# A change to a kernel

A Trainium2 kernel in raw Bass. Each change is traced through the code before it is run; then its result is given, and at the end why.

## The inputs

From the reference program:

~~~python
kernel_name = 'mk_gnn_ffn_d4_gnn_r8_4c58d2'
~~~

The reference program's inputs, by name, type and shape:

~~~text
x: float32 [6250, 256]
src: int32 [100000]
dst: int32 [100000]
edge_attr_64: float32 [100000, 64]
node_vec1: float32 [6250, 1]
L0_gnn_ln_gamma: float32 [256]
L0_gnn_ln_beta: float32 [256]
L0_gnn_Wq: float32 [256, 256]
L0_gnn_bq: float32 [256]
L0_gnn_Wk: float32 [256, 256]
L0_gnn_bk: float32 [256]
L0_gnn_Wv: float32 [256, 256]
L0_gnn_bv: float32 [256]
L0_gnn_Wskip: float32 [256, 256]
L0_gnn_bskip: float32 [256]
L0_ffn_gamma: float32 [256]
L0_ffn_beta: float32 [256]
L0_ffn_Wr: float32 [256, 8]
L0_ffn_br: float32 [8]
L0_ffn_W1: float32 [8, 256, 512]
L0_ffn_b1: float32 [8, 512]
L0_ffn_W2: float32 [8, 512, 256]
L0_ffn_b2: float32 [8, 256]
L1_gnn_w0: float32 [256, 256]
L1_gnn_w1: float32 [256, 256]
L1_ffn_W_gat: float32 [256, 16]
L1_ffn_att_src: float32 [4, 4]
L1_ffn_att_dst: float32 [4, 4]
L1_ffn_b_gat: float32 [16]
L1_ffn_ln_gamma: float32 [16]
L1_ffn_ln_beta: float32 [16]
L1_ffn_W1: float32 [4, 256, 512]
L1_ffn_b1: float32 [4, 512]
L1_ffn_W2: float32 [4, 512, 256]
L1_ffn_b2: float32 [4, 256]
L1_ffn_edge_index: int32 [2, 131072]
L2_gnn_W_self: float32 [256, 256]
L2_gnn_W_func: float32 [256, 256]
L2_gnn_W_att: float32 [1, 576]
L2_ffn_router_w: float32 [8, 256]
L2_ffn_w1: float32 [8, 256, 256]
L2_ffn_b1: float32 [8, 256]
L2_ffn_w2: float32 [8, 256, 256]
L2_ffn_b2: float32 [8, 256]
L3_gnn_weight: float32 [256, 256]
L3_gnn_attn_l: float32 [4, 64]
L3_gnn_attn_r: float32 [4, 64]
L3_ffn_gate_w: float32 [256, 8]
L3_ffn_gate_b: float32 [8]
L3_ffn_w1: float32 [8, 256, 1024]
L3_ffn_b1: float32 [8, 1024]
L3_ffn_w2: float32 [8, 1024, 256]
L3_ffn_b2: float32 [8, 256]
~~~

## The kernel

This version passes the check below. Parts that the changes do not touch are left out, as marked.

~~~python
from contextlib import ExitStack
import concourse.bass as bass
from concourse import mybir
F32 = mybir.dt.float32
BF16 = mybir.dt.bfloat16
I32 = mybir.dt.int32
U32 = mybir.dt.uint32
ALU = mybir.AluOpType
ACT = mybir.ActivationFunctionType
AX = mybir.AxisListType
ds = bass.ds
P = 128
N = 6250
D = 256
DC = D // P
T = -(-N // P)
LAST = N - (T - 1) * P
Q = 4
EPS = 1e-5
GATHERED = 8
FAR = 1.0e30
class Phase:
    def __init__(self, nc, name):
        self.nc, self.name, self.ctx, self.sems = nc, name, ExitStack(), []
    def __enter__(self):
        return self
    def sb(self, name, shape, dt=F32):
        return self.ctx.enter_context(self.nc.sbuf_tensor(f"{self.name}_{name}", shape, dt))
    def ps(self, name, shape, dt=F32):
        return self.ctx.enter_context(self.nc.psum_tensor(f"{self.name}_{name}", shape, dt))
    def sem(self, name):
        s = self.ctx.enter_context(self.nc.semaphore(f"{self.name}_{name}"))
        self.sems.append(s)
        return s
    gathered = []
    def gathered_sem(self, slot):
        self.sems.append(self.gathered[slot])
        return self.gathered[slot]
# ... lines 39 to 50 left out
def steps(eng, n, stages, lead=4, tail=0, unroll=2, in_order=False):
# ... lines 52 to 70 left out
def wait_free(eng, sem, count, q, need=1):
    if not fixed(q) or count >= need:
        eng.wait_ge(sem, count)
def bc(ap, axis, shape):
    return ap.unsqueeze(axis).to_broadcast(shape)
# ... lines 76 to 79 left out
        made = ph.sem("made")
# ... lines 81 to 105 left out
        self.tiles = -(-(self.cols + T) // (2 * Q)) * 2 * Q
        self.quads = self.tiles // Q
# ... lines 108 to 112 left out
    def __init__(self, nc, ph, L, first, n, slots=(0, 1, 2, 3), unroll=4):
        used = [q for q in range(n) if q % unroll in slots]
        assert len(slots) <= 4 and first + len(used) <= L.quads and unroll in (2, 4)
        self.L, self.first, self.n, self.slots, self.unroll = L, first, n, slots, unroll
        self.uses = [len([q for q in used if q % unroll == s]) for s in slots]
        self.rec = ph.sb("moved", [P, len(slots), 5 * Q], I32)
        self.fetched = [ph.sem(f"fetched{k}") for k in range(len(slots))]
        self.stored = [ph.gathered_sem(4 + k) for k in range(len(slots))]
        self.taken = ph.sem("move_taken")
# ... lines 122 to 135 left out
        self.bound = pool.to_reg(P * self.L.tiles - 1)
# ... lines 137 to 149 left out
    def run(self, block, with_sp=True):
        if with_sp:
            @block.sync
            def _(sp):
                steps(sp, self.n, [(0, self.fetch(sp))], unroll=self.unroll)
                self.fetched_all(sp)
        @block.gpsimd
        def _(pool):
            self.start(pool)
            steps(pool, self.n, [(0, self.move(pool))], unroll=self.unroll)
class Carrier:
    def __init__(self, nc, ph, parts):
        self.parts, self.quads = parts, sum(n for _, _, n in parts)
        self.rec = ph.sb("carried", [P, self.quads, 5 * Q], I32)
        self.fetched = ph.sem("records_fetched")
        self.stored = [ph.gathered_sem(4 + k) for k in range(4)]
        self.taken = ph.sem("records_taken")
    def fetch(self, sp):
        at = 0
        for L, first, n in self.parts:
# ... lines 170 to 173 left out
    def landed(self, sp):
        for k in range(4):
            uses = len(range(k, self.quads, 4))
            if uses:
                sp.wait_ge(self.stored[k], 16 * Q * uses)
# ... lines 179 to 191 left out
    def run(self, block, with_sp=True):
        if with_sp:
            @block.sync
            def _(sp):
                self.fetch(sp)
                self.landed(sp)
        @block.gpsimd
        def _(pool):
            self.start(pool)
            self.move(pool, 0, self.quads)
class Unmoved:
    def __init__(self, lists):
        self.lists, self.next = lists, [0] * len(lists)
    def take(self, quads):
        parts = []
        for k, L in enumerate(self.lists):
# ... lines 208 to 213 left out
    def moved(self, L):
        return self.next[self.lists.index(L)] == L.columns
def make_edges(nc, ctx, L, extra=False):
    sb = lambda n, s, dt: ctx.enter_context(nc.sbuf_tensor(f"{L.name}_{n}", s, dt))
    L.src = sb("src", [P, L.tiles], I32)
    L.dst = sb("dst", [P, L.tiles], F32)
    L.extra = sb("extra", [P, L.tiles], F32) if extra else None
    L.block = sb("block", [1, L.tiles], I32)
# ... lines 222 to 224 left out
        loaded = ph.sem("loaded")
        with nc.Block() as block:
            @block.sync
            def _(sp):
                sp.dma_start(rec[:].rearrange("p t k -> p (t k)"),
                             L.dram.rearrange("(p t) k -> p (t k)", p=P)).then_inc(loaded, 16)
                sp.dma_start(L.block[:], L.block_d).then_inc(loaded, 16)
                sp.wait_ge(loaded, 32)
# ... lines 233 to 240 left out
def count_edges(nc, core, L, src_d, dst_d, attr_d=None, watt_d=None, beside=None, clear=None):
    C, K, TE = L.cols, L.chunk, L.tiles
    G = C // K
# ... lines 244 to 248 left out
    with Phase(nc, f"count_{L.name}") as ph:
        carrier = Carrier(nc, ph, beside) if beside else None
        cq = -(-C // Q)
        W = cq * Q
        src = ph.sb("src", [P, W], I32)
        dst = ph.sb("dst", [P, W], I32)
        di = ph.sb("di", [P, W], I32)
        buck = ph.sb("buck", [P, W])
        far = ph.sb("far", [P, W])
# ... lines 258 to 262 left out
        quads = lambda ap: ap.rearrange("p (c j) -> p c j", j=Q)
        FT = TE // 8
        fill = ph.sb("fill", [P, FT, 4], I32)
        NB = 4
        oh = ph.sb("oh", [P, NB, C], BF16)
        at = ph.sb("at", [P, NB, C])
        same = ph.sb("same", [P, 2, G, K])
        groups = ph.sb("groups", [P, T, G + 1])
        before = ph.sb("before", [P, T, G + 1])
        keep = ph.sb("keep", [P, T, G + 1])
        base = ph.sb("base", [P, T])
# ... lines 274 to 284 left out
        block_sb = ph.sb("block", [1, TE], I32)
# ... lines 286 to 290 left out
        listed, filled, d, placed, tot, colsum, colend, blksum, slots, nothing, written, attr_in = [
            ph.sem(n) for n in ("listed", "filled", "dve", "placed", "tot", "colsum", "colend", "blksum", "slots",
                                "nothing", "written", "attr_in")]
# ... lines 294 to 308 left out
        with nc.Block() as block:
# ... lines 310 to 347 left out
            def _(dve):
# ... lines 349 to 411 left out
                for k in range(T):
                    if k >= NB:
                        dve.wait_ge(summed, k - NB + 1)
                    dve.scalar_tensor_tensor(out=by_group(at[:, k % NB, :]), in0=by_group(buck[:, 0:C]),
                                             scalar=float(k), in1=bc(before[:, k, 0:G], 2, [P, G, K]),
                                             op0=ALU.is_equal, op1=ALU.mult).then_inc(looked, 1)
# ... lines 418 to 448 left out
            def _(pe):
# ... lines 450 to 453 left out
                for k in range(T):
                    pe.wait_ge(looked, k + 1)
                    for h in range(2):
                        ins = pe.matmul(place[:, h, 0:C // 2], core.ident[:],
                                        at[:, k % NB, h * (C // 2):(h + 1) * (C // 2)],
# ... lines 459 to 466 left out
                ins.then_inc(blksum, 1)
            @block.gpsimd
            def _(pool):
                pool.iota(slot_i[:], pattern=[[1, TE]], base=0, channel_multiplier=0).then_inc(slots, 1)
                if attr_d is not None:
                    pool.wait_ge(attr_in, 16)
                    for q in range(NA):
                        par = q % AB
                        pool.wait_ge(att_sem[par], 16 * parts_in * (q // AB + 1))
                        pool.tensor_tensor(attr[:, par], attr[:, par], bc(w3[:], 1, [P, AC, 64]), ALU.mult
                                           ).then_inc(weighed, 1)
                if carrier:
# ... lines 479 to 493 stand in the diff
        self.mark(ins)
        self.eng.wait_ge(self.sem, self.first + self.k)
def copy_f(dve, out, in_):
    return dve.tensor_scalar(out, in_, 1.0, None, ALU.mult)
def rows_of(table, t, a=0, b=None):
    return table[ds(t * P, P), a:(table.shape[1] if b is None else b)]
def statistics(nc, core, inp, name, beside=None):
    with Phase(nc, name) as ph:
        st = ph.sb("st", [P, T, 6])
        half = ph.sb("half", [P, T])
        mean = ph.sb("mean", [P, T])
# ... lines 505 to 508 left out
        with nc.Block() as block:
# ... lines 510 to 538 left out
            def _(act):
                act.wait_ge(own2, 8)
                act.activation(sq[:], ve[:], ACT.Sqrt).then_inc(sq_ready, 1)
def normalize(nc, core, out, name, add=True, beside=None):
    with Phase(nc, name) as ph:
        z_ready = ph.sem("z_ready")
        carrier = Carrier(nc, ph, beside) if beside else None
        with nc.Block() as block:
# ... lines 547 to 549 left out
            def _(act):
                def scale(t, par):
                    act.activation(out[:, ds(t, 1), :].rearrange("p o d -> p (o d)"),
                                   core.x[:, ds(t, 1), :].rearrange("p o d -> p (o d)"), ACT.Identity,
                                   bias=core.nmean[:, ds(t, 1)], scale=core.rstd[:, ds(t, 1)]).then_inc(z_ready, 1)
                steps(act, T, [(0, scale)])
# ... lines 556 to 567 left out
        got, turned, copied = [ph.sem(n) for n in ("got", "turned", "copied")]
        pieces = []
        for k, (dst, w) in enumerate(parts):
# ... lines 571 to 574 left out
            def _(sp):
                for k, dst, w, r0, n in pieces:
                    sp.dma_start(raw[0:n, k, :], w[r0:r0 + n, :]).then_inc(got, 16)
# ... lines 578 to 596 left out
def project(nc, core, name, inp, nout, w_loads, w_sb=None, bias_loads=(), affine=None, add_to_x=False,
            stores=(), keep_z=None, to_sbuf=(), att=(), att_loads=(), beside=None):
    with Phase(nc, name) as ph:
        carrier = Carrier(nc, ph, beside) if beside else None
        W = w_sb if w_sb is not None else ph.sb("w", [P, DC, nout])
# ... lines 602 to 608 left out
        bias = ph.sb("bias", [P, nout]) if bias_loads else None
# ... lines 610 to 612 left out
        (loaded, z_raw, aff, z_ready, turned, zt_ready, out_done, evac, own_att, sbuf_done, xadd) = [
            ph.sem(n) for n in ("loaded", "z_raw", "affine", "z_ready", "turned", "zt_ready", "out_done", "evac",
                                "own_att", "sbuf_done", "xadd")]
        st = [ph.sem("stored0"), ph.sem("stored1")]
# ... lines 617 to 742 left out
G4 = 4
S8 = 8
def gather_quad(pool, table, ix, rows, sem, bound):
    for j in range(Q):
        pool.indirect_dma_start(rows[:, j, :], None, table, bass.IndirectOffsetOnAxis(ap=ix[:, j:j + 1], axis=0),
                                bounds_check=bound, oob_is_err=False).then_inc(sem, 16)
def blocks_of(nc, engine, L, q, tiles=Q):
    _, vals = nc.values_load_multi_w_load_instructions(L.block[0:1, ds(q * tiles, tiles)], engines=(engine,),
                                                       min_val=0, max_val=T - 1,
                                                       skip_runtime_bounds_check_because="made below T on chip")
    return vals
def edge_max(nc, core, L, name, heads, table, width, val, best, queries=None, extra=None, kept=None,
             beside=None, along=None, s_out=None):
    H, W, dot = heads, width, queries is not None
    R = table.shape[1] if along is not None else W
    with Phase(nc, name) as ph:
        ix = ph.sb("ix", [P, G4, Q], I32)
        rows = ph.sb("rows", [P, G4, Q, R])
        laid = [ph.sem(f"laid{k}") for k in range(G4)] if along is not None else None
        parts = ph.sb("parts", [P, 2, P], BF16)
        rem = ph.sb("rem", [P, 2, Q * H])
        far = ph.sb("far", [P, G4, Q, P], BF16)
        pt = ph.sb("pt", [P, 2, P], BF16)
        sel = ph.sb("sel", [P, Q * H, P], BF16)
        top = ph.sb("top", [P, Q, H])
        ptp = ph.ps("ptp", [P, P], BF16)
        mx = ph.ps("mx", [P, 4, 512])
# ... lines 770 to 774 left out
        got = [ph.gathered_sem(k) for k in range(G4)]
        s4 = ph.sb("s4", [P, S8, Q, P], BF16)
        s_stored = [ph.sem(f"s_stored{k}") for k in range(S8)] if s_out is not None else None
        minus_far = ph.sb("minus_far", [P, 1])
        if dot:
            st = ph.sb("st", [P, 2, Q, P])
            prod = ph.sb("prod", [P, Q, W])
            stp = ph.ps("stp", [P, Q, P], BF16)
# ... lines 783 to 788 left out
                def lay(q, slot):
                    sp.wait_ge(got[slot], (q - slot) * (16 * Q // G4) + 16 * Q)
                    sp.dma_start(along[:, ds(q * Q, Q), :], rows[:, slot, :, W:R]).then_inc(laid[slot], 16)
# ... lines 792 to 830 left out
                def index(q, slot):
                    wait_free(act, got[slot % G4], (q - slot % G4) * (16 * Q // G4), q)
                    act.copy(ix[:, slot % G4, :], L.src[:, ds(q * Q, Q)]).then_inc(ix_ready, 1)
                def copy_st(q, slot):
                    act.wait_ge(st_turned, q + 1)
                    wait_free(act, q_done, q - 1, q)
                    act.copy(st[:, slot % 2], stp[:]).then_inc(st_ready, 1)
                def copy_pt(q, slot):
                    act.wait_ge(pt_turned, q + 1)
                    wait_free(act, mx_done, (q - 1) * Q, q)
                    act.copy(pt[:, slot % 2, :], ptp[:]).then_inc(pt_ready, 1)
                def exclude(q, slot):
                    act.wait_ge(s_ready, q + 1)
                    wait_free(act, mx_done, (q - 3) * Q, q)
                    act.activation(far[:, slot % G4], s4[:, slot], ACT.Identity, bias=minus_far[:],
                                   scale=FAR).then_inc(far_ready, 1)
# ... lines 847 to 866 left out
                def turn_parts(q, slot):
                    pe.wait_ge(parts_own, (q + 1) * 5)
                    wait_free(pe, pt_ready, q, q)
                    pe.transpose(ptp[:], parts[:, slot % 2, :],
                                 core.ident_b[:]).then_inc(pt_turned, 1)
# ... lines 872 to 967 left out
def edge_sum(nc, core, L, name, acc, width, table=None, heads=0, val=None, ma=None, slope=None,
             scale=1.0, along=None, beside=None, fold=False):
    H, W = heads, width
    HA = H * (2 if slope is not None else 1)
    R = W + H
    with Phase(nc, name) as ph:
        ix = ph.sb("ix", [P, G4, Q], I32)
        assert not fold or (H == 1 and along is not None)
        rows = ph.sb("rows", [P, G4, Q, R if fold else W])
        s4 = ph.sb("s4", [P, G4 if H else S8, Q, P])
        one_set = ph.sem("one_set")
        o = ph.ps("o", [P, Q, 512])
        (ix_ready, taken, s_ready, out_done, acc_own, rows_used) = [ph.sem(n) for n in (
            "ix_ready", "taken", "s_ready", "out_done", "acc_own", "rows_used")]
# ... lines 982 to 989 left out
            st = ph.sb("st", [P, 2, Q, P], BF16)
            wr = ph.sb("weighted", [P, 2, Q, H if fold else R])
            me = ph.sb("me", [P, 2, Q, HA])
# ... lines 993 to 995 left out
            stp = ph.ps("stp", [P, 2, 2 * Q, P], BF16)
            mep = ph.ps("mep", [P, 2, 512])
# ... lines 998 to 1003 left out
        with nc.Block() as block:
# ... lines 1005 to 1036 left out
                def index(q, slot):
                    wait_free(act, got[slot % G4], (q - slot % G4) * (16 * Q // G4), q)
                    act.copy(ix[:, slot % G4, :], L.src[:, ds(q * Q, Q)]).then_inc(ix_ready, 1)
                def copy_st(q, slot):
                    act.wait_ge(st_turned, q + 1)
                    wait_free(act, me_done, q - 1, q)
                    act.copy(st[:, slot % 2], stp[:, slot % 2, 0:Q]).then_inc(st_ready, 1)
# ... lines 1044 to 1108 left out
            def _(dve):
                if H:
                    oe = Own(dve, e_own, e_per)
# ... lines 1112 to 1117 left out
                    hi, mid, lo = (ma_parts[:, :, k, :] for k in range(3))
# ... lines 1119 to 1123 left out
                    if fold:
                        dve.memset(rows[:, :, :, W:R], 1.0).then_inc(one_set, 1)
                def onehot(q, slot):
                    if H:
                        wait_free(dve, st_turned, q - 7, q)
                        wait_free(dve, wide_ready, q - 7, q)
                    else:
                        wait_free(dve, out_done, (q - 7) * Q, q)
                    dve.tensor_tensor((s4b if H else s4)[:, slot], bc(core.row[:], 1, [P, Q, P]),
                                      bc(L.dst[:, ds(q * Q, Q)], 2, [P, Q, P]), ALU.is_equal).then_inc(s_ready, 1)
                def exponent(q, slot):
                    if slope is None:
                        yield
                    dve.wait_ge(me_done, q + 1)
                    wait_free(dve, ex_ready, q - 1, q)
                    oe.at(q)
                    eb, mb, v = e[:, slot % 2], me[:, slot % 2], val[:, ds(q * Q, Q), :]
# ... lines 1141 to 1143 left out
                    oe.wait()
                    if slope is None:
                        oe.mark(dve.tensor_tensor(eb, v, mb, ALU.subtract))
                    else:
                        oe.mark(dve.tensor_tensor(eb, v, mb[:, :, H:], ALU.add))
                        yield
                        oe.wait()
# ... lines 1151 to 1153 left out
                        oe.wait()
                        oe.mark(dve.tensor_tensor(eb, eb, mb[:, :, 0:H], ALU.subtract))
                def weigh(q, slot):
                    yield
                    dve.wait_ge(ex_ready, q + 1)
                    dve.wait_ge(got[slot % G4], (q - slot % G4) * (per_quad // G4) + per_quad)
                    src = rows[:, slot % G4]
                    r = wr[:, slot % 2]
                    c = W // H
                    by_head = lambda ap: ap.rearrange("p q (h c) -> p q h c", h=H)
                    dve.tensor_tensor(by_head(r[:, :, 0:W]), by_head(src), bc(r[:, :, W:R], 3, [P, Q, H, c]),
                                      ALU.mult).then_inc(rows_used, 1)
                def add(q, slot):
                    b = blocks_of(nc, mybir.EngineType.DVE, L, q)
                    for j in range(Q):
                        dve.wait_ge(out_done, q * Q + (j + 1))
                        wait_free(dve, acc_own, q * Q + j, q)
                        a = acc[:, ds(b[j], 1), :]
                        dve.tensor_tensor(a, a, o[:, j, 0:R].unsqueeze(1), ALU.add).then_inc(acc_own, 1)
                        yield
                if H:
                    steps(dve, n, [(0, onehot), (2, exponent)] + [(4, weigh)] * (not fold)
# ... lines 1176 to 1181 stand in the diff
        tb = ph.sb("tb", [P, 2, table.shape[1]]) if table is not None else None
        v = ph.sb("v", [P, 2, D])
        den = ph.sb("den", [P, T, 2 * heads]) if heads else None
        has = ph.sb("has", [P, T, 2]) if select else None
        got = [ph.sem("got0"), ph.sem("got1")]
        own, pre = ph.sem("own"), ph.sem("pre")
        per = 1 + 2 * (heads > 0) + 2 * select
        carrier = Carrier(nc, ph, beside) if beside else None
        with nc.Block() as block:
            if carrier:
                carrier.run(block, with_sp=table is None)
            if table is not None:
                @block.sync
                def _(sp):
                    if carrier:
                        carrier.fetch(sp)
                    def load(t, par):
                        wait_free(sp, own, (t - 1) * per, t)
                        sp.dma_start(tb[:, par, :], rows_of(table, t)).then_inc(got[par], 16)
                    steps(sp, T, [(0, load)])
# ... lines 1202 to 1204 left out
            def _(dve):
# ... lines 1206 to 1214 left out
                def tile(t, par):
# ... lines 1216 to 1218 left out
                    if heads:
                        c = W // heads
                        wait_free(dve, own, t * per - per, t)
# ... lines 1222 to 1224 left out
                        dve.wait_ge(got[par], (t - par) * 8 + 16)
                        own_part = tb[:, par, D:2 * D] if select else tb[:, par, 0:D]
# ... lines 1227 to 1235 left out
class Core:
    def __init__(self, nc, ctx):
        sb = lambda n, s, dt=F32: ctx.enter_context(nc.sbuf_tensor(n, s, dt))
# ... lines 1239 to 1242 left out
        self.row = sb("row", [P, P])
        self.part = sb("part", [P, 1])
        self.ident_b = sb("ident_b", [P, P], BF16)
        self.ident4_b = sb("ident4_b", [P, 4, P], BF16)
        Phase.gathered = [ctx.enter_context(nc.semaphore(f"gathered{k}")) for k in range(GATHERED)]
# ... lines 1248 to 1251 left out
        zeroed, got = ph.sem("zeroed"), ph.sem("got")
        with nc.Block() as block:
            @block.vector
            def _(dve):
                dve.memset(core.x[:, T - 1, :], 0.0).then_inc(zeroed, 1)
            @block.sync
            def _(sp):
                sp.dma_start(core.x[:, 0:T - 1, :], x[0:(T - 1) * P, :].rearrange("(t p) d -> p t d", p=P)).then_inc(got, 16)
                sp.wait_ge(zeroed, 1)
                sp.dma_start(core.x[0:LAST, T - 1, :], x[(T - 1) * P:N, :]).then_inc(got, 16)
                sp.wait_ge(got, 32)
# ... lines 1263 to 1267 left out
            def _(sp):
                sp.dma_start(out[0:(T - 1) * P, :].rearrange("(t p) d -> p t d", p=P), core.x[:, 0:T - 1, :]).then_inc(stored, 16)
                sp.dma_start(out[(T - 1) * P:N, :], core.x[0:LAST, T - 1, :]).then_inc(stored, 16)
                sp.wait_ge(stored, 32)
def fill(nc, name, items):
    with Phase(nc, name) as ph:
        with nc.Block() as block:
            @block.vector
            def _(dve):
                for ap, v in items:
                    dve.memset(ap, v)
def layer0_gnn(nc, core, main, unmoved, w):
    pairs = nc.dram_tensor("pairs", [T * P, 2 * D], F32).ap()
    along = nc.dram_tensor("along", [P, main.tiles, D], F32).ap()
    skip = nc.dram_tensor("skip", [T * P, D], F32).ap()
    with ExitStack() as ctx:
        sb = lambda n, s, dt=F32: ctx.enter_context(nc.sbuf_tensor(n, s, dt))
        acc = sb("l0_acc", [P, T, D + 4])
# ... lines 1286 to 1299 left out
        best = sb("l0_best", [P, T, 4])
        score = sb("l0_score", [P, main.tiles, 4])
# ... lines 1302 to 1317 left out
        sb = lambda n, s, dt=F32: ctx.enter_context(nc.sbuf_tensor(f"{name}_{n}", s, dt))
# ... lines 1319 to 1356 left out
                def _(sp):
                    carrier.fetch(sp)
                    carrier.landed(sp)
            @block.gpsimd
            def _(pool):
                pool.iota(run_i[:], pattern=[[1, runs]], base=0, channel_multiplier=0).then_inc(numbered, 1)
                if carrier:
                    carrier.start(pool)
                    carrier.move(pool, 0, carrier.quads)
# ... lines 1366 to 1374 left out
            def _(pe):
                pe.wait_ge(ranked, 1)
                pe.matmul(pre[:], core.tri[:], flat(both[:]), start=True, stop=True)
                pe.matmul(totp[:], core.ones[:], flat(both[:]), start=True, stop=True).then_inc(counted, 1)
# ... lines 1379 to 1471 left out
            def _(sp):
                for g in range(G4):
                    sp.wait_ge(put[g], 16 * K * len(range(g, T, G4)))
            @block.scalar
            def _(act):
                def stage(t, slot):
                    wait_free(act, put[slot], (t - slot) * (16 * K // G4), t)
                    act.copy(ix[:, slot, :], R.put[:, ds(t, 1), :].rearrange("p o k -> p (o k)"))
                    act.copy(rows[:, slot, :], z[:, ds(t, 1), :].rearrange("p o d -> p (o d)")).then_inc(staged, 1)
                steps(act, T, [(0, stage)], unroll=G4)
# ... lines 1482 to 1630 left out
            def _(act):
                def stage(t, slot):
                    wait_free(act, got[slot], (t - slot) * (16 * K // G4), t)
                    act.copy(ix[:, slot, :], R.take[:, ds(t, 1), :].rearrange("p o k -> p (o k)")).then_inc(staged, 1)
                steps(act, T, [(0, stage)], unroll=G4)
# ... lines 1636 to 1681 left out
def mixture(nc, core, name, logits, mode, k, z, w1, b1, w2, b2, act_fn, capacity=None, beside=(None, None)):
    with ExitStack() as ctx:
        R = Routing(nc, ctx, name, w1.shape[0], k)
# ... lines 1685 to 1720 left out
def layer3_ffn(nc, core, w):
    E = w["w1"].shape[0]
# ... lines 1723 to 1731 left out
def gat_self(nc, core, acc, ma, own_rows):
    H, C = 4, 4
# ... lines 1734 to 1752 left out
            def _(act):
                act.wait_ge(ready, 1)
                act.activation(flat(ex[:]), flat(ex[:]), ACT.Exp).then_inc(done, 1)
def gat_sum(nc, core, L, acc, kept, ma, s_in, slope):
    H, W = 4, 16
    HA, R, B = 2 * H, W + H, 8
# ... lines 1759 to 1780 left out
            def _(sp):
                def load(q, slot):
                    wait_free(sp, out_done, q - 7, q)
                    sp.dma_start(s8[:, slot], s_in[:, ds(q * B, B), :]).then_inc(s_loaded[slot], 16)
                steps(sp, n, [(0, load)], unroll=S8, lead=8)
# ... lines 1786 to 1813 left out
                def copy_st(q, slot):
                    act.wait_ge(st_turned, q + 1)
                    wait_free(act, me_done, q - 1, q)
                    act.copy(st[:, slot % 2], stp[:, slot % 2]).then_inc(st_ready, 1)
                def expo(q, slot):
                    act.wait_ge(e_own, (q + 1) * 4)
                    wait_free(act, parts_own, (q - 1) * 2, q)
                    act.activation(wr[:, slot % 2, :, W:R], e[:, slot % 2], ACT.Exp).then_inc(ex_ready, 1)
# ... lines 1822 to 1894 left out
def gat_scores(nc, core, acc, scores, w):
    H, C = 4, 4
# ... lines 1897 to 1909 left out
            def _(sp):
                for k, a in enumerate((w["b_gat"], w["ln_gamma"], w["ln_beta"])):
                    sp.dma_start(cst[:, k, :], a.rearrange("(o n) -> o n", o=1).to_broadcast([P, F])
                                 ).then_inc(loaded, 16)
# ... lines 1914 to 1945 left out
            def _(act):
                act.wait_ge(own, 13)
                act.activation(root[:], var[:], ACT.Sqrt).then_inc(rooted, 1)
def layer1_ffn(nc, core, gat, unmoved, w):
    HE = 16
    table = nc.dram_tensor("gat_table", [T * P, 4 + HE], F32).ap()
    onehots = nc.dram_tensor("gat_onehots", [P, gat.tiles, P], BF16).ap()
    with ExitStack() as ctx:
# ... lines 1954 to 1956 left out
        ma = sb("gat_ma", [P, T, 8])
        acc = sb("gat_acc", [P, T, HE + 4])
        own_rows = sb("gat_own", [P, T, 4 + HE])
        statistics(nc, core, core.x, "gat_stat", beside=unmoved.take(3))
        with nc.sbuf_tensor("gat_kept", [P, gat.tiles, 4 + HE], F32) as kept:
            project(nc, core, "gat_proj", core.x, HE, [(0, w["W_gat"])],
                    stores=[(table, "out", 0, HE, 4), (table, a_src, 0, 4, 0)],
                    to_sbuf=[(own_rows[:, :, 4:], 0)],
                    att=[(a_src, 0, 4, 4), (ma[:, :, 4:], 0, 4, 4)],
                    att_loads=[(0, w["att_src"].rearrange("(o h) e -> o (h e)", o=1)),
                               (1, w["att_dst"].rearrange("(o h) e -> o (h e)", o=1))],
                    beside=unmoved.take(gat.columns))
            assert unmoved.moved(gat)
            with ExitStack() as c4:
                make_edges(nc, c4, gat)
                load_edges(nc, gat)
                copy_all(nc, "gat_copy", [(ma[:, :, 0:4], a_src[:]), (own_rows[:, :, 0:4], a_src[:])])
                edge_max(nc, core, gat, "gat_max", 4, table, 4 + HE, kept[:, :, 0:4], ma[:, :, 0:4], kept=kept,
                         s_out=onehots)
                gat_self(nc, core, acc, ma, own_rows)
                gat_sum(nc, core, gat, acc, kept, ma, onehots, 0.2)
        gat_scores(nc, core, acc, scores, w)
        with nc.sbuf_tensor("gat_z", [P, T, D], F32) as z:
            normalize(nc, core, z, "gat_norm", add=False)
            mixture(nc, core, "m1", scores, "top", 2, z, w["W1"], w["b1"], w["W2"], w["b2"], ACT.Gelu)
def copy_all(nc, name, pairs):
    with Phase(nc, name) as ph:
        with nc.Block() as block:
            @block.vector
            def _(dve):
# ... lines 1987 to 2013 stand in the diff
    table = nc.dram_tensor("l3_table", [T * P, D + 4], F32).ap()
    left = nc.dram_tensor("l3_left", [T * P, 4], F32).ap()
    with ExitStack() as ctx:
        sb = lambda n, s, dt=F32: ctx.enter_context(nc.sbuf_tensor(n, s, dt))
        al = sb("l3_al", [P, T, H])
        ar = sb("l3_ar", [P, T, H])
        statistics(nc, core, core.x, "l3_stat")
        project(nc, core, "l3_proj", core.x, D, [(0, w["weight"])],
                stores=[(table, "out", 0, D, 0), (left, al, 0, H, 0), (table, ar, 0, H, D)],
                att=[(al, 0, H, C), (ar, 0, H, C)],
                att_loads=[(0, w["attn_l"].rearrange("(o h) e -> o (h e)", o=1)),
                           (1, w["attn_r"].rearrange("(o h) e -> o (h e)", o=1))])
        with Phase(nc, "l3_mix") as ph:
            idx = ph.sb("idx", [P, T, 2], I32)
            ix = ph.sb("ix", [P, G4, 2], I32)
            rows = ph.sb("rows", [P, G4, D + 4])
# ... lines 2030 to 2035 left out
            zeroed, listed, staged, taken, kept, own, ready, done, mix = [ph.sem(n) for n in (
                "zeroed", "listed", "staged", "taken", "kept", "own", "ready", "done", "mix")]
            got = [ph.gathered_sem(k) for k in range(G4)]
            with nc.Block() as block:
# ... lines 2040 to 2049 left out
                def _(act):
                    act.wait_ge(listed, 64)
                    def stage(t, slot):
                        wait_free(act, got[slot], (t - slot) * 8, t)
# ... lines 2054 to 2057 left out
                    act.activation(alpha[:].rearrange("p t h -> p (t h)"), alpha[:].rearrange("p t h -> p (t h)"),
                                   ACT.Exp).then_inc(done, 1)
                @block.gpsimd
                def _(pool):
                    bound = pool.to_reg(N - 1)
                    def gather(t, slot):
                        wait_free(pool, kept, t - 3, t)
                        pool.wait_ge(staged, t + 1)
                        pool.sem_inc(taken, 1)
                        pool.indirect_dma_start(rows[:, slot, :], None, table,
                                                bass.IndirectOffsetOnAxis(ap=ix[:, slot, 0:1], axis=0),
                                                bounds_check=bound, oob_is_err=False).then_inc(got[slot], 16)
                        pool.indirect_dma_start(lrow[:, slot, :], None, left,
                                                bass.IndirectOffsetOnAxis(ap=ix[:, slot, 1:2], axis=0),
                                                bounds_check=bound, oob_is_err=False).then_inc(got[slot], 16)
# ... lines 2073 to 2107 left out
def gnn_stack_kernel(nc, a, out):
    w = [{k[len(p):]: v for k, v in a.items() if k.startswith(p)} for p in LAYERS]
    E = a["src"].shape[0]
# ... lines 2111 to 2156 left out
~~~

## The check

Each version is built for the chip and then run in the instruction-level simulator with its race detector on. The run must end, and the outputs must be finite and agree with the reference within bounds. A version can fail by a data race, a semaphore race, a deadlock, NaN or inf, wrong values, a read of memory that it has not written, or a refusal by the build. The simulator fills memory that was never written with NaN and refuses most reads of bytes that still belong to an earlier tile. The race detector takes semaphore waits and drains, with what follows from them, as order. Queue order serves between TensorE's matmuls and transposes, except in the row-tile case below; on another engine it does not order a compute instruction's write after an earlier compute instruction's read, whatever the distance. It also counts as data races, when nothing orders them, two engines on one PSUM bank and 32-partition quadrant, reads included; two matmuls from different row tiles of one tiling mode into one bank and quadrant; and two Pool instructions in which different Q7 cores both read or both write the same 16 partitions, the cores being counted from each operand's start partition. A wait on an engine's compute instruction covers its earlier compute instructions. Most reads of SBUF or PSUM bytes last written under another tensor's name are refused, padding included.

## Change 1, to the kernel above

~~~diff
--- before.py
+++ after.py
@@ -479,15 +479,15 @@
                     carrier.start(pool)
                     carrier.move(pool, 0, carrier.quads)
 class Own:
-    def __init__(self, eng, sem, per, base=0):
-        self.eng, self.sem, self.per, self.base = eng, sem, per, base
+    def __init__(self, eng, sem, per, base=0, most=None):
+        self.eng, self.sem, self.per, self.base, self.most = eng, sem, per, base, most or per
     def at(self, q):
         self.first, self.k = q * self.per + self.base, 0
         return self
     def mark(self, ins):
         self.k += 1
         ins.then_inc(self.sem, 1)
-        assert self.k <= self.per
+        assert self.k <= self.most
     def wait(self):
         self.eng.wait_ge(self.sem, self.first + self.k)
     def then(self, ins):
@@ -1176,6 +1176,275 @@
                           + [(7 if fold else 6, add)], unroll=S8, lead=8)
                 else:
                     steps(dve, n, [(0, onehot), (3, add)], unroll=S8, lead=8)
+def edge_softmax(nc, core, L, name, table, along, acc, val, zd, slope):
+    n, U, CH, W, G = L.quads, 24, 8, D, 3
+    R = W + 1
+    assert n % CH == 0 and U == CH * G
+    with Phase(nc, name) as ph:
+        ix = ph.sb("ix", [P, G4, Q], I32)
+        rows = ph.sb("rows", [P, G4, Q, table.shape[1]])
+        s4 = ph.sb("s4", [P, U, Q, P], BF16)
+        parts = ph.sb("parts", [P, 2, P], BF16)
+        rem = ph.sb("rem", [P, 2, Q])
+        far = ph.sb("far", [P, G4, Q, P], BF16)
+        pt = ph.sb("pt", [P, 2, P], BF16)
+        sel = ph.sb("sel", [P, Q, P], BF16)
+        minus_far = ph.sb("minus_far", [P, 1])
+        top = ph.sb("top", [P, Q])
+        best = ph.sb("best", [P, T, 1])
+        now = ph.sb("now", [P, G, T, 2])
+        now_parts = ph.sb("now_parts", [P, G, T, 3, 2], BF16)
+        now_rest = ph.sb("now_rest", [P, T, 2])
+        drop = ph.sb("drop", [P, G])
+        fade = ph.sb("fade", [P, G])
+        laid_rows = ph.sb("laid_rows", [P, G4, Q, R])
+        st = ph.sb("st", [P, 2, Q, P], BF16)
+        me = ph.sb("me", [P, 2, Q, 2])
+        e = ph.sb("e", [P, 2, Q, 1])
+        ex = ph.sb("ex", [P, 2, Q, 1])
+        ws = ph.sb("ws", [P, G4, Q, P])
+        o = ph.ps("o", [P, Q, 512])
+        mx = ph.ps("mx", [P, 2, 512])
+        stp = ph.ps("stp", [P, 2, Q, P], BF16)
+        both = ph.ps("both", [P, 512])
+        ptp = both[:, 0:P // 2].bitcast(BF16)
+        mep = both[:, P // 2:P // 2 + 2 * Q * 6].rearrange("p (s k) -> p s k", s=2)
+        (made, ix_ready, taken, val_ready, parts_own, far_ready, pt_turned, pt_ready, mx_done, top_own, upd_own,
+         s_ready, refreshed, fade_ready, faded, st_turned, st_ready, me_done, e_own, ex_ready, ws_ready, out_done,
+         acc_own, begun) = [ph.sem(k) for k in (
+             "made", "ix_ready", "taken", "val_ready", "parts_own", "far_ready", "pt_turned", "pt_ready", "mx_done",
+             "top_own", "upd_own", "s_ready", "refreshed", "fade_ready", "faded", "st_turned", "st_ready", "me_done",
+             "e_own", "ex_ready", "ws_ready", "out_done", "acc_own", "begun")]
+        got = [ph.gathered_sem(k) for k in range(G4)]
+        laid = [ph.sem(f"laid{k}") for k in range(G4)]
+        loaded = [ph.sem(f"loaded{k}") for k in range(G4)]
+        landed = lambda q, slot: (q - slot % G4) * (16 * Q // G4) + 16 * Q
+        moved = lambda q, slot: (q - slot % G4) * (16 // G4) + 16
+        with nc.Block() as block:
+            @block.sync
+            def _(sp):
+                def lay(q, slot):
+                    sp.wait_ge(got[slot], landed(q, slot))
+                    sp.dma_start(along[:, ds(q * Q, Q), :], rows[:, slot, :, 0:W]).then_inc(laid[slot], 16)
+                def load(q, slot):
+                    sp.wait_ge(laid[slot], moved(q, slot))
+                    wait_free(sp, out_done, (q - 3) * Q, q)
+                    sp.dma_start(laid_rows[:, slot, :, 0:W], along[:, ds(q * Q, Q), :]).then_inc(loaded[slot], 16)
+                steps(sp, n, [(16, load), (3, lay)], unroll=G4, lead=20)
+            @block.gpsimd
+            def _(pool):
+                pool.memset(minus_far[:], -FAR).then_inc(made, 1)
+                pool.memset(sel[:], 0.0).then_inc(made, 1)
+                for k in range(3):
+                    pool.wait_ge(made, k + 2)
+                    pool.affine_select(out=sel[:], in_=sel[:], compare_op=ALU.not_equal, fill=1.0,
+                                       base=-k * Q, pattern=[[-1, Q], [0, P]],
+                                       channel_multiplier=1).then_inc(made, 1)
+                bound = pool.to_reg(N - 1)
+                def gather(q, slot):
+                    wait_free(pool, val_ready, q - (G4 - 1), q)
+                    wait_free(pool, laid[slot], (q - slot) * (16 // G4), q, G4)
+                    pool.wait_ge(ix_ready, q + 1)
+                    pool.sem_inc(taken, 1)
+                    gather_quad(pool, table, ix[:, slot], rows[:, slot], got[slot], bound)
+                steps(pool, n, [(0, gather)], unroll=G4, lead=8)
+            @block.scalar
+            def _(act):
+                def index(q, slot):
+                    wait_free(act, got[slot % G4], (q - slot % G4) * (16 * Q // G4), q)
+                    act.copy(ix[:, slot % G4, :], L.src[:, ds(q * Q, Q)]).then_inc(ix_ready, 1)
+                def exclude(q, slot):
+                    act.wait_ge(s_ready, q + 1)
+                    wait_free(act, mx_done, (q - 3) * Q, q)
+                    act.activation(far[:, slot % G4], s4[:, slot], ACT.Identity, bias=minus_far[:],
+                                   scale=FAR).then_inc(far_ready, 1)
+                def copy_pt(q, slot):
+                    act.wait_ge(pt_turned, q + 1)
+                    wait_free(act, mx_done, (q - 1) * Q, q)
+                    act.copy(pt[:, slot % 2, :], ptp).then_inc(pt_ready, 1)
+                def fading(q, slot):
+                    if slot % CH == CH - 1:
+                        act.wait_ge(refreshed, q + 1)
+                        act.activation(fade[:, slot // CH:slot // CH + 1], drop[:, slot // CH:slot // CH + 1], ACT.Exp
+                                       ).then_inc(fade_ready, CH)
+                def copy_st(q, slot):
+                    act.wait_ge(st_turned, q + 1)
+                    wait_free(act, me_done, q - 1, q)
+                    act.copy(st[:, slot % 2], stp[:, slot % 2]).then_inc(st_ready, 1)
+                def expo(q, slot):
+                    act.wait_ge(e_own, (q + 1) * 4)
+                    wait_free(act, ws_ready, q - 1, q)
+                    act.activation(ex[:, slot % 2], e[:, slot % 2], ACT.Exp).then_inc(ex_ready, 1)
+                def weigh_s(q, slot):
+                    act.wait_ge(ex_ready, q + 1)
+                    wait_free(act, out_done, (q - 3) * Q, q)
+                    for j in range(Q):
+                        ins = act.activation(ws[:, slot % G4, j, :], s4[:, slot, j, :], ACT.Identity,
+                                             scale=ex[:, slot % 2, j, :])
+                    ins.then_inc(ws_ready, 1)
+                act.wait_ge(made, 1)
+                steps(act, n, [(0, index), (3, exclude), (5, copy_pt), (9, fading), (15, copy_st), (18, expo),
+                               (19, weigh_s)], unroll=U, lead=U)
+            @block.tensor
+            def _(pe):
+                pe.wait_ge(made, 5)
+                pe.wait_ge(begun, 5)
+                def turn_parts(q, slot):
+                    pe.wait_ge(parts_own, (q + 1) * 5)
+                    wait_free(pe, pt_ready, q, q)
+                    pe.transpose(ptp, parts[:, slot % 2, :], core.ident_b[:]).then_inc(pt_turned, 1)
+                def spread(q, slot):
+                    pe.wait_ge(pt_ready, q + 1)
+                    pe.wait_ge(far_ready, q + 1)
+                    wait_free(pe, top_own, q - 1, q)
+                    for j in range(Q):
+                        out = mx[:, slot % 2, j * P:(j + 1) * P]
+                        pe.matmul(out, far[:, slot % G4, j, :], core.ident_b[:], start=True, stop=False,
+                                  skip_group_check=True)
+                        pe.matmul(out, sel[:, j, :], pt[:, slot % 2, :], start=False, stop=True,
+                                  skip_group_check=True).then_inc(mx_done, 1)
+                def turn_s(q, slot):
+                    pe.wait_ge(s_ready, q + 1)
+                    wait_free(pe, st_ready, q - 1, q)
+                    for j in range(Q):
+                        ins = pe.transpose(stp[:, slot % 2, j, :], s4[:, slot, j, :], core.ident_b[:])
+                    ins.then_inc(st_turned, 1)
+                def maxima(q, slot):
+                    b = blocks_of(nc, mybir.EngineType.PE, L, q)
+                    pe.wait_ge(st_ready, q + 1)
+                    pe.wait_ge(refreshed, q + (CH - slot % CH))
+                    wait_free(pe, e_own, (q - 1) * 4, q)
+                    for j in range(Q):
+                        ins = pe.matmul(mep[:, slot % 2, j * 6:(j + 1) * 6], st[:, slot % 2, j, :],
+                                        now_parts[:, slot // CH, ds(b[j], 1)].rearrange("p o k h -> p (o k h)"),
+                                        start=True, stop=True)
+                    ins.then_inc(me_done, 1)
+                def collect(q, slot):
+                    pe.wait_ge(loaded[slot % G4], moved(q, slot))
+                    pe.wait_ge(ws_ready, q + 1)
+                    for j in range(Q):
+                        wait_free(pe, acc_own, q * Q + (j - Q + 1), q)
+                        pe.matmul(o[:, j, 0:R], ws[:, slot % G4, j, :], laid_rows[:, slot % G4, j, :],
+                                  start=True, stop=True).then_inc(out_done, 1)
+                steps(pe, n, [(20, collect), (16, maxima), (15, turn_s), (5, turn_parts), (6, spread)], unroll=U,
+                      lead=U, in_order=True)
+            @block.vector
+            def _(dve):
+                dve.memset(parts[:], 0.0).then_inc(begun, 1)
+                dve.memset(best[:], -FAR).then_inc(begun, 1)
+                dve.memset(now[:, :, :, 0:1], -FAR).then_inc(begun, 1)
+                dve.tensor_copy(now[:, :, :, 1:2], bc(zd, 1, [P, G, T, 1])).then_inc(begun, 1)
+                dve.memset(laid_rows[:, :, :, W:R], 1.0).then_inc(begun, 1)
+                dve.memset(acc[:], 0.0).then_inc(begun, 1)
+                dve.wait_ge(begun, 6)
+                op, oe, orf = Own(dve, parts_own, 5), Own(dve, e_own, 4), Own(dve, refreshed, 1, 1 - CH, CH)
+                def onehot(q, slot):
+                    wait_free(dve, ws_ready, q - (U - 1), q)
+                    dve.tensor_tensor(s4[:, slot], bc(core.row[:], 1, [P, Q, P]),
+                                      bc(L.dst[:, ds(q * Q, Q)], 2, [P, Q, P]), ALU.is_equal).then_inc(s_ready, 1)
+                def score(q, slot):
+                    dve.wait_ge(got[slot % G4], landed(q, slot))
+                    dve.tensor_tensor(val[:, ds(q * Q, Q), :], rows[:, slot % G4, :, W:W + 1],
+                                      L.extra[:, ds(q * Q, Q)].unsqueeze(2), ALU.add).then_inc(val_ready, 1)
+                    yield
+                def split(q, slot):
+                    dve.wait_ge(val_ready, q + 1)
+                    op.at(q)
+                    v = val[:, ds(q * Q, Q), :].rearrange("p q o -> p (q o)")
+                    hi, mid, lo = (parts[:, slot % 2, k * Q:(k + 1) * Q] for k in range(3))
+                    r = rem[:, slot % 2, :]
+                    wait_free(dve, pt_turned, q - 1, q)
+                    op.mark(copy_f(dve, hi, v))
+                    yield
+                    op.wait()
+                    op.mark(dve.tensor_tensor(r, v, hi, ALU.subtract))
+                    yield
+                    op.wait()
+                    op.mark(dve.tensor_copy(mid, r))
+                    yield
+                    op.wait()
+                    op.mark(dve.tensor_tensor(r, r, mid, ALU.subtract))
+                    yield
+                    op.wait()
+                    op.mark(dve.tensor_copy(lo, r))
+                def update(q, slot):
+                    b = blocks_of(nc, mybir.EngineType.DVE, L, q)
+                    wait_free(dve, upd_own, q * Q, q)
+                    dve.wait_ge(mx_done, q * Q + Q)
+                    dve.tensor_reduce(top[:], mx[:, slot % 2, :].rearrange("p (q k) -> p q k", q=Q), AX.X,
+                                      ALU.max).then_inc(top_own, 1)
+                    yield
+                    dve.wait_ge(top_own, q + 1)
+                    for j in range(Q):
+                        wait_free(dve, upd_own, q * Q + j, q)
+                        m = best[:, ds(b[j], 1), :]
+                        dve.tensor_tensor(m, m, top[:, j:j + 1].unsqueeze(1), ALU.max).then_inc(upd_own, 1)
+                        yield
+                def refresh(q, slot):
+                    if slot % CH < CH - 1:
+                        return
+                    g = slot // CH
+                    b = blocks_of(nc, mybir.EngineType.DVE, L, q - (CH - 1))
+                    dve.wait_ge(upd_own, (q + 1) * Q)
+                    wait_free(dve, me_done, q - (U - 1), q)
+                    orf.at(q)
+                    m = now[:, g, :, 0:1]
+                    hi, mid, lo = (now_parts[:, g, :, k, :] for k in range(3))
+                    orf.mark(dve.tensor_tensor(m, best[:], now[:, g, :, 1:2], ALU.add))
+                    yield
+                    orf.wait()
+                    orf.mark(dve.scalar_tensor_tensor(out=m, in0=m, scalar=slope, in1=m, op0=ALU.mult, op1=ALU.max))
+                    yield
+                    orf.wait()
+                    orf.mark(dve.tensor_copy(hi, now[:, g]))
+                    yield
+                    orf.wait()
+                    orf.mark(dve.tensor_tensor(now_rest[:], now[:, g], hi, ALU.subtract))
+                    yield
+                    orf.wait()
+                    orf.mark(dve.tensor_copy(mid, now_rest[:]))
+                    yield
+                    orf.wait()
+                    orf.mark(dve.tensor_tensor(now_rest[:], now_rest[:], mid, ALU.subtract))
+                    yield
+                    orf.wait()
+                    orf.mark(dve.tensor_copy(lo, now_rest[:]))
+                    orf.mark(dve.tensor_tensor(drop[:, g:g + 1].unsqueeze(1), now[:, (g + G - 1) % G, ds(b[0], 1), 0:1],
+                                               now[:, g, ds(b[0], 1), 0:1], ALU.subtract))
+                def exponent(q, slot):
+                    dve.wait_ge(me_done, q + 1)
+                    wait_free(dve, ex_ready, q - 1, q)
+                    oe.at(q)
+                    eb, mb, v = e[:, slot % 2], me[:, slot % 2], val[:, ds(q * Q, Q), :]
+                    oe.mark(dve.tensor_reduce(mb, mep[:, slot % 2, :].rearrange("p (q k h) -> p q h k", q=Q, k=3),
+                                              AX.X, ALU.add))
+                    yield
+                    oe.wait()
+                    oe.mark(dve.tensor_tensor(eb, v, mb[:, :, 1:2], ALU.add))
+                    yield
+                    oe.wait()
+                    oe.mark(dve.scalar_tensor_tensor(out=eb, in0=eb, scalar=slope, in1=eb, op0=ALU.mult, op1=ALU.max))
+                    yield
+                    oe.wait()
+                    oe.mark(dve.tensor_tensor(eb, eb, mb[:, :, 0:1], ALU.subtract))
+                def add(q, slot):
+                    b = blocks_of(nc, mybir.EngineType.DVE, L, q)
+                    if slot % CH == 0:
+                        g = slot // CH
+                        dve.wait_ge(fade_ready, q + CH)
+                        wait_free(dve, acc_own, q * Q, q)
+                        a = acc[:, ds(b[0], 1), :]
+                        dve.tensor_scalar(a, a, fade[:, g:g + 1], None, ALU.mult).then_inc(faded, CH)
+                        yield
+                    dve.wait_ge(faded, q + (CH - slot % CH))
+                    for j in range(Q):
+                        dve.wait_ge(out_done, q * Q + (j + 1))
+                        wait_free(dve, acc_own, q * Q + j, q)
+                        a = acc[:, ds(b[j], 1), :]
+                        dve.tensor_tensor(a, a, o[:, j, 0:R].unsqueeze(1), ALU.add).then_inc(acc_own, 1)
+                        yield
+                steps(dve, n, [(0, onehot), (3, score), (4, split), (7, update), (8, refresh), (16, exponent),
+                               (21, add)], unroll=U, lead=U)
 def finish_gnn(nc, core, name, acc, heads, table=None, select=False, beside=None):
     W = D
     with Phase(nc, name) as ph:
@@ -1987,27 +2256,27 @@
                 for dst, src in pairs:
                     dve.tensor_copy(dst, src)
 def layer2_gnn(nc, core, main, w):
-    feats = nc.dram_tensor("l2_feats", [T * P, 4 + D], F32).ap()
+    feats = nc.dram_tensor("l2_feats", [T * P, D + 4], F32).ap()
     along = nc.dram_tensor("l2_along", [P, main.tiles, D], F32).ap()
     own_part = nc.dram_tensor("l2_own", [T * P, 2 * D], F32).ap()
     with ExitStack() as ctx:
         sb = lambda n, s, dt=F32: ctx.enter_context(nc.sbuf_tensor(n, s, dt))
-        wt = sb("l2_w", [P, DC, 2 * D])
-        z_src = sb("l2_zsrc", [P, T, 4])
-        ma = sb("l2_ma", [P, T, 2])
-        score = sb("l2_score", [P, main.tiles, 1])
-        load_transposed(nc, core, [(wt[:, :, 0:D], w["W_self"]), (wt[:, :, D:], w["W_func"])], "l2_turn")
-        statistics(nc, core, core.x, "l2_stat")
-        fill(nc, "l2_fill", [(z_src[:], 0.0), (ma[:], -FAR)])
-        project(nc, core, "l2_proj", core.x, 2 * D, [], w_sb=wt, add_to_x=True,
-                stores=[(feats, "out", D, 2 * D, 4), (own_part, "z", 0, D, 0), (own_part, "out", 0, D, D),
-                        (feats, z_src, 0, 4, 0)],
-                att=[(z_src[:, :, 0:1], D, 1, D), (ma[:, :, 1:2], D, 1, D)],
-                att_loads=[(0, w["W_att"][0:1, 0:D]), (1, w["W_att"][0:1, D:2 * D])])
-        edge_max(nc, core, main, "l2_max", 1, feats, 4, score, ma[:, :, 0:1], extra=main.extra, along=along)
+        zd = sb("l2_zd", [P, T, 1])
         acc = sb("l2_acc", [P, T, D + 1])
-        fill(nc, "l2_fill_acc", [(acc[:], 0.0)])
-        edge_sum(nc, core, main, "l2_sum", acc, D, heads=1, val=score, ma=ma, slope=0.01, along=along, fold=True)
+        with ExitStack() as early:
+            sb = lambda n, s, dt=F32: early.enter_context(nc.sbuf_tensor(n, s, dt))
+            wt = sb("l2_w", [P, DC, 2 * D])
+            z_src = sb("l2_zsrc", [P, T, 4])
+            load_transposed(nc, core, [(wt[:, :, 0:D], w["W_self"]), (wt[:, :, D:], w["W_func"])], "l2_turn")
+            statistics(nc, core, core.x, "l2_stat")
+            fill(nc, "l2_fill", [(z_src[:], 0.0)])
+            project(nc, core, "l2_proj", core.x, 2 * D, [], w_sb=wt, add_to_x=True,
+                    stores=[(feats, "out", D, 2 * D, 0), (own_part, "z", 0, D, 0), (own_part, "out", 0, D, D),
+                            (feats, z_src, 0, 4, D)],
+                    att=[(z_src[:, :, 0:1], D, 1, D), (zd[:], D, 1, D)],
+                    att_loads=[(0, w["W_att"][0:1, 0:D]), (1, w["W_att"][0:1, D:2 * D])])
+        with nc.sbuf_tensor("l2_score", [P, main.tiles, 1], F32) as score:
+            edge_softmax(nc, core, main, "l2_edges", feats, along, acc, score, zd[:], 0.01)
         finish_gnn(nc, core, "l2_finish", acc, 1, table=own_part, select=True)
 def layer3_gnn(nc, core, src_d, dst_d, w):
     H, C = 4, D // 4
~~~

### Trace

1. Inventory.
- `Own` gains `most`, which only loosens the assert.
- New `edge_softmax` replaces `edge_max`, `fill` and `edge_sum` in layer 2. Its one-hot and ring depths include U=24, G=3 and G4=4, and its chunks are CH=8 quads long. Its PSUM is `o`, `mx`, `stp` and `both`, the last holding views `ptp` and `mep`. It has 24 named semaphores plus `got`, `laid` and `loaded`.
- `layer2_gnn`: `feats` columns move to D+4 order, `zd` replaces `ma`, and `wt` and `z_src` sit in an inner stack.

2. `Own(dve, refreshed, 1, 1 - CH, CH)`. At q=7, `first` = 7-7 = 0 and eight marks bring 8. At q=15, `first` = 8 and the end is 16. `maxima` waits `q + (CH - slot % CH)`: q=8 gives 16, q=15 gives 16. `fading` at q=15 waits 16. The counts agree, and k=8 satisfies `self.k <= self.most`.

3. Feats layout. `(feats, "out", D, 2 * D, 0)` fills columns 0..255 and `(feats, z_src, 0, 4, D)` fills 256..259. `lay` takes `0:W` and `score` takes `W:W+1`, so the readers match. `z_src` columns 1..3 come from `fill`. `laid_rows` column W is set by a memset counted in `begun`; PE waits 5, and that memset is the fifth.

4. Softmax arithmetic. Is the fade right at chunk c? `drop` is the previous chunk's `now` less this chunk's, at the first block of the chunk. Assuming block-sorted lists, only that block can carry earlier sums. For the first chunk, `now[2]` is -FAR and exp gives 0 on an `acc` of zeros. A node still without edges has equal values in two later chunks, giving factor 1. The values hold.

5. PSUM space in bytes per partition: `o` 4×2048, `mx` 2×2048, `stp` 2·4·128·2 = 2048, `both` 2048. The total is 16384, all eight banks, so it fits. But `stp`'s two halves now share one bank, and `ptp` (bytes 0..255) shares a bank with `mep` (bytes 256..447).

6. `stp`: can PE's `turn_s(q+1)` write while ACT's `copy_st(q)` reads? Its own wait, `wait_free(pe, st_ready, q - 1, q)`, allows it. PE is `in_order=True` with `(16, maxima), (15, turn_s)`, so in trip q+16 `maxima(q)` comes first and holds PE at `pe.wait_ge(st_ready, q + 1)`. That closes `stp`. `mx` alternates banks and `top_own >= q-1` frees the one written. `o` has one bank per j, and `acc_own >= (q-1)*4 + j + 1` frees it.

7. `both`: can `maxima(q)` write `mep` while DVE's `exponent(q-1)` reads the other half in the same bank? Take q=18, PE trip 34.
- Its waits are `st_ready >= 19`, `refreshed >= 24` and `e_own >= 17*4 = 68`. 68 means exponents 0..16 are finished; exponent(17) needs its first mark, 69.
- `collect(14)` earlier in that trip waits `ws_ready >= 15`, reaching exponent(14).
- In trip 33, `turn_parts(28)` waits `parts_own >= 145`, that is split(28), DVE trip 32, while exponent(17) is in DVE trip 33. `spread(27)` waits `top_own >= 26`, that is update(25), also DVE trip 32.
- `refreshed >= 24` comes from refresh(23), DVE trip 31.
- `copy_st(18)` on ACT in trip 33 follows `copy_pt(28)` and, from trip 32, `expo(14)`.
Nothing printed puts exponent(17)'s `tensor_reduce` of `mep` before PE's matmuls of q=18. The halves are disjoint in bytes but lie in one bank and the same quadrants.

8. The other sharing: `turn_parts` against `exponent`. In trip 34, after `maxima(18)`, PE issues `turn_parts(29)`, which waits `parts_own >= 150` (split(29), DVE trip 33) and `pt_ready >= 29`. exponent(18), DVE trip 34, becomes ready at `me_done >= 19`, just when the transpose may start. Does DVE wait for that transpose first? split(30) waits `pt_turned >= 29`, which is turn_parts(28); update(27) waits `mx_done >= 112`, which is spread(27) in PE trip 33. Neither covers turn_parts(29). So these two waits leave a PE write and a DVE read of one bank unordered.

9. A third pair in that bank: ACT's `copy_pt(29)` reads `ptp` after `pt_turned >= 30`, and DVE's exponent(18) reads `mep`. copy_pt has only `mx_done` besides. The Trainium skill's PSUM page counts ScalarE and VectorE reads of one bank and quadrant as a collision, even at disjoint columns, so the byte split gives no protection.

10. Does the left-out body of `steps` matter? Its interleaving of yields is not printed. The stage numbers and `in_order=True` fix the trips, and exponent(q-1) against maxima(q) is guarded only by the counts in step 7. An extra hidden wait is not shown by any printed line.

11. update's waits before its first write to `best` are `mx_done >= 68`, `top_own >= 17` and `upd_own >= 64`; none is an increment of refresh's first add. With update's generator ahead of refresh, the j=0 write can follow the read with no covering wait. This rests on the hidden interleaving, so it is a possible second race of the same kind.

12. Deadlock. SP puts `load(q)` ahead of `lay(q+13)`. load(20) waits `out_done >= 68`, collect(16) in PE trip 36. That needs adds through quad 15 and gathers through about quad 32, whose buffers need laid(28) and older, issued in earlier SP trips. No cycle appears. `gather` waits both `val_ready` and `laid`, which protects `rows`.

13. New operands: Pool's compute instructions touch only SBUF (`sel`, `minus_far`), and `affine_select` links wait `made` at 2, 3, 4. `mep` writes are fp32 and the `ptp` transpose writes unit-step bf16 in whole words. Each DVE operation takes at most one PSUM tensor input. None is refused by a printed rule.

14. Weighing. Arithmetic, counts, bank total and progress hold. By the waits counted, the bank shared by `ptp` and `mep` leaves PE against DVE unordered, and ACT against DVE as well; `best` is a further candidate. The forecast is a data race reported on PSUM tensor `both`, met as soon as `exponent` begins to overlap PE's next work.

Verdict before the run: it fails with a data race (chance of passing: 10 in 100).

### Result

The version failed with a data race.

~~~text
PsumBankConflict: PSUM bank conflict (core 0): PE WRITE(l2_edges_both) and the earlier Activation READ(l2_edges_both) both use PSUM bank 7, partitions 0-31, and nothing orders them: the earlier instruction is Activation instruction #4633 and engine PE is only synchronized with Activation instructions through #4632.
Prior Instruction I-30945 : ACT TensorCopy wait:S[l2_edges_mx_done]>=36 out=[dt.bfloat16@l2_edges_pt_set:[[256, 128], [1, 128]]] in=[dt.bfloat16@l2_edges_both_set:[[1024, 128], [1, 128]]]  update:S[l2_edges_pt_ready]++1
Current Instruction I-32600 :  PE Matmult out=[dt.float32@l2_edges_both_set+64:[[512, 128], [1, 6]]] in=[dt.bfloat16@l2_edges_now_parts_set:R[PE_tmp_32598][[882, 128], [1, 6]], dt.bfloat16@l2_edges_st_set:[[1024, 128], [1, 128]]] start_tensor_calc=True stop_tensor_calc=True tile_size=(128, 128) tile_position=(0, 0) 
~~~

## Trying a fix

PE #32600 writes six fp32 words at `both` +64, so it is a `maxima` matmul into `mep`. ACT's earlier read, with `mx_done` >= 36 = (10-1)*4, is `copy_pt(10)` of `ptp`, also bank 7. `copy_pt(10)` and `copy_st(0)` fall in ACT trip 15; `maxima(0)` waits `st_ready >= 1`, which covers ACT only through #4632, one instruction short. The line `both = ph.ps("both", [P, 512])` sets this off. Steps 7 to 9 found the bank's other pairs. A repair must give `ptp` and `mep` separate banks. All eight are used, so `mx` has to give one up, and `spread` must then wait for the preceding reduce. The same slip remains between the halves of `mep`: `e_own >= (q-1)*4` leaves the reduce of `exponent(q-1)` open against `maxima(q)`. One more count closes it.

~~~diff
--- before.py
+++ after.py
@@ -1205,9 +1205,10 @@
         ws = ph.sb("ws", [P, G4, Q, P])
         o = ph.ps("o", [P, Q, 512])
-        mx = ph.ps("mx", [P, 2, 512])
+        mx = ph.ps("mx", [P, 512])
         stp = ph.ps("stp", [P, 2, Q, P], BF16)
-        both = ph.ps("both", [P, 512])
-        ptp = both[:, 0:P // 2].bitcast(BF16)
-        mep = both[:, P // 2:P // 2 + 2 * Q * 6].rearrange("p (s k) -> p s k", s=2)
+        ptb = ph.ps("ptb", [P, 512])
+        meb = ph.ps("meb", [P, 512])
+        ptp = ptb[:, 0:P // 2].bitcast(BF16)
+        mep = meb[:, 0:2 * Q * 6].rearrange("p (s k) -> p s k", s=2)
         (made, ix_ready, taken, val_ready, parts_own, far_ready, pt_turned, pt_ready, mx_done, top_own, upd_own,
          s_ready, refreshed, fade_ready, faded, st_turned, st_ready, me_done, e_own, ex_ready, ws_ready, out_done,
@@ -1297,7 +1298,7 @@
                     pe.wait_ge(pt_ready, q + 1)
                     pe.wait_ge(far_ready, q + 1)
-                    wait_free(pe, top_own, q - 1, q)
+                    wait_free(pe, top_own, q, q)
                     for j in range(Q):
-                        out = mx[:, slot % 2, j * P:(j + 1) * P]
+                        out = mx[:, j * P:(j + 1) * P]
                         pe.matmul(out, far[:, slot % G4, j, :], core.ident_b[:], start=True, stop=False,
                                   skip_group_check=True)
@@ -1314,5 +1315,5 @@
                     pe.wait_ge(st_ready, q + 1)
                     pe.wait_ge(refreshed, q + (CH - slot % CH))
-                    wait_free(pe, e_own, (q - 1) * 4, q)
+                    wait_free(pe, e_own, (q - 1) * 4 + 1, q)
                     for j in range(Q):
                         ins = pe.matmul(mep[:, slot % 2, j * 6:(j + 1) * 6], st[:, slot % 2, j, :],
@@ -1372,5 +1373,5 @@
                     wait_free(dve, upd_own, q * Q, q)
                     dve.wait_ge(mx_done, q * Q + Q)
-                    dve.tensor_reduce(top[:], mx[:, slot % 2, :].rearrange("p (q k) -> p q k", q=Q), AX.X,
+                    dve.tensor_reduce(top[:], mx[:].rearrange("p (q k) -> p q k", q=Q), AX.X,
                                       ALU.max).then_inc(top_own, 1)
                     yield
~~~

Banks come to 4 for `o` and one each for `mx`, `stp`, `ptb` and `meb`: eight. `ptb` is guarded by `pt_ready`, `meb` by the new `e_own` count, and `mx` by `top_own >= q`. The new wait makes spread(q) need update(q-1) in the same trip; the PE work that DVE needs for it comes earlier in `in_order`, so no cycle appears. The likeliest remaining risk is the hidden yield order: `exponent` may block before `add` frees `o` for `collect`, or `best` may race. Chance of passing: 66 in 100.

The patched version deadlocked.

~~~text
DeadlockException: Deadlock detected!
simulate(): machine quiescent with 21 timeline(s) still parked — deadlock:
  Core 0: PE waits for DVE, DVE waits for PE.
  The program has branches, so an instruction said to be still to come may never run.
  Core 0: PE is stuck at I-32891 (Matmult, kernel.py:1328): l2_edges_acc_own (Sem190) is 0 and must be >= 1. DVE I-38608 (TensorTensor, kernel.py:1445) would add 1, but comes 10 instructions after I-38587, where DVE is stuck; 255 more instructions would add to it.
  Core 0: DVE is stuck at I-38587 (EventSemaphore, just before kernel.py:1420): l2_edges_me_done (Sem198) is 5 and must be >= 6. PE I-32937 (Matmult, kernel.py:1319) would add 1, but comes 13 instructions after I-32891, where PE is stuck; 58 more instructions would add to it.
[cut]
~~~

### A second try, on top of the first

The run shows no bank conflict any more: it passed `maxima(0)` and stopped later, on a fault the race had hidden. The trace's step 12 had missed it. PE is parked in trip 21 at `collect(1)`, j=0, whose wait is 1*4 + (0-4+1) = 1 on `acc_own`; that count is `add(0)`, DVE trip 21. DVE in the same trip has yielded from `add` after the fade and is parked at `exponent(5)`, `me_done >= 6`. That is `maxima(5)`, also PE trip 21, listed behind `collect`. The patched `spread` takes no part. Each side thus needs the other's same trip. Later trips would likely meet it too, since `add` yields between its four blocks. A repair must make DVE's trip rest on PE's preceding one; stage 17 for `exponent` does, and keeps PE's order, which guards `stp`.

~~~diff
--- before.py
+++ after.py
@@ -1445,5 +1445,5 @@
                         dve.tensor_tensor(a, a, o[:, j, 0:R].unsqueeze(1), ALU.add).then_inc(acc_own, 1)
                         yield
-                steps(dve, n, [(0, onehot), (3, score), (4, split), (7, update), (8, refresh), (16, exponent),
+                steps(dve, n, [(0, onehot), (3, score), (4, split), (7, update), (8, refresh), (17, exponent),
                                (21, add)], unroll=U, lead=U)
 def finish_gnn(nc, core, name, acc, heads, table=None, select=False, beside=None):
~~~

In trip T, `add`, `exponent`, `update` and `split` on DVE now need PE only through trip T-1, and `ex_ready` only ACT's T-1. PE's trip T may need DVE's trip T for `acc_own`, `e_own` and `top_own`, so no circle remains. `expo` at stage 18 still follows `exponent`. Ring depths and counts are unchanged. What remains is what the stops hid: an ordering slip at `best` or in the fade, or wrong values. Chance of passing: 70 in 100.

The patched version passed the check.

The run confirms that both stops are gone, though not on a chip. Separate banks and the stage shift cure them; the `e_own` count was never run alone. "A repair must give `ptp` and `mep` separate banks" is too strong: waits that order every cross-engine pair in the bank would also do. "`mx` has to give one up" is false: `o` held four banks and could have. The claim that the old `e_own` count leaves `exponent(q-1)` open against `maxima(q)` holds only up to q=4 in the unshifted order; later `collect(q-4)`, ahead of `maxima(q)` on PE, waits for `add(q-5)`, which follows `exponent(q-1)` by a trip. "A repair must make DVE's trip rest on PE's preceding one" is also too strong: PE's `collect` could instead stand behind `maxima` and `turn_s`, which breaks this circle and keeps the guard of `stp`. The patch gives up filling one `mx` half while DVE reduces the other. That `copy_st(0)` is #4632 was a guess at the left-out `steps`, as was the order of yields.

## Why change 1 failed

Bank and quadrant decide the first fault, by the check's text: two engines there need an order, reads included. In the earlier kernel `edge_max` had its own `ptp` tensor, and `mep` belonged to `edge_sum`, another phase. The Trainium skill's PSUM page says a TensorE write against a ScalarE read in one bank and quadrant raises PSUM_COLLISION, even at disjoint columns, so an overlap in time is an error on the chip too.

The second fault's rule is that each engine's queue is in order: a parked wait also holds back what stands behind it. PE's `collect` stands before `maxima`, and DVE's `exponent` before the rest of `add`. If `exponent` waits for `maxima` of the same trip while `collect` waits for `add` of the same trip, neither can move. The waits were in the change from the start.

The trace in hindsight. The forecast of a data race on `both` was right. Steps 5 and 14 decided it: `ptp` and `mep` share its bank. The reported pair, `maxima` against `copy_pt`, was never named.

Step 7's "`copy_st(18)` on ACT in trip 33 follows `copy_pt(28)`" rests on the left-out body of `steps`; the message speaks against it, since PE was synchronized only through the instruction before `copy_pt(10)`.

Step 14's "as soon as `exponent` begins to overlap" is false: the reported pair is ACT and PE, likely at `maxima(0)`, before any `exponent` has run. Its "progress hold" is false too.

Step 12's "No cycle appears" is what the deadlock refutes. It followed SP, the gathers and the adds, and never set `collect` and `add` beside `maxima` and `exponent` in one trip.

The counts of steps 8 and 9 recount correctly, but no run reported their DVE pairs. Separate banks remove them.

Step 7's "Nothing printed puts exponent(17)'s `tensor_reduce` of `mep` before PE's matmuls of q=18" is false. It counted only `ws_ready` for `collect(14)`, whose j=3 also waits `acc_own >= 56`. That is the end of `add(13)` in DVE trip 34, behind `exponent(17)` in trip 33, and PE issues `collect(14)` before `maxima(18)`. Step 10's "guarded only by the counts in step 7" fails in the same way. The gap is real only at the start, for `maxima(1)` to `maxima(4)`, before `collect` has such a wait. The added `e_own` count closes it there, and it also orders the pair after the stage shift, which puts `exponent(q-1)` in the same trip as `maxima(q)`. Step 11's doubt about `best` also rested on left-out lines; the patched version keeps every wait of `update` and `refresh` and passes, so it is likely no race.

To carry over. When a change packs two PSUM tensors into one bank, list every engine that reads or writes either one, and check that each cross-engine pair is ordered, by its own wait or through waits that stand earlier on the queue. Disjoint bytes do not help, and a wait on a neighbouring instruction covers only what precedes it on that queue. For progress, write down for each pair of engines which trip of the other each wait needs: if both need the other's same trip, directly or through a third engine, the order inside the trip has to be checked as well.
